# Four-layer graph network: attention, graph convolutions, hyperbolic layers

A Trainium2 kernel in raw Bass, and a series of changes to it. Each change is traced through the code, then its result is given.

One core runs five engine programs in a block, ordered across engines by semaphores and within an engine by drains and some semaphores. SP loads the adjacency in units through four slots, ACT turns them into bytes and SP transposes them into `adj_t`; meanwhile PE forms attention scores and Pool and DVE split the exponentials into half-precision parts for the products. Four layers follow in eight chunks of four 128-row blocks: PE aggregates and applies weights into PSUM, ACT evacuates and computes Relu, squares, Ln and Tanh, Pool takes powers and roots and adds the layer 1 bias and the self-loops, and DVE does most of the rest. In the last layer DVE builds the exponential map in small columns of `hyp`, adds the result to `x`, and SP stores each chunk on `x_done`. Scratch views such as `tmp`, `hs`, `v0`, `act_junk` and `g_f` overlay buffers of the attention phase.

## The inputs

The reference program's inputs, by name, type and shape:

~~~text
x: float32 [4096, 128]
adj: float32 [4096, 4096]
L0_gnn_t: float32 []
L0_gnn_alpha: float32 []
L0_gnn_beta: float32 []
L1_gnn_kernel: float32 [128, 128]
L1_gnn_bias: float32 [128]
L1_gnn_beta: float32 [4096]
L2_gnn_W: float32 [128, 128]
L2_gnn_b: float32 [128]
L3_gnn_embed: float32 [128, 128]
L3_gnn_layer: float32 [256, 128]
L3_gnn_embed_bias: float32 [128]
L3_gnn_layer_bias: float32 [128]
~~~

## The kernel

This version passes the check below. Parts that the changes do not touch are left out, as marked.

~~~python
from contextlib import ExitStack
import concourse.bass as bass
from concourse import mybir
F32, F16 = mybir.dt.float32, mybir.dt.float16
U8, U16, F8 = mybir.dt.uint8, mybir.dt.uint16, mybir.dt.float8e4
ALU, ACT = mybir.AluOpType, mybir.ActivationFunctionType
N, D = 4096, 128
P = 128
NB = N // P
NP = NB // 2
BC = 4
NCH = NB // BC
CW = BC * P
HALF = N // 2
NG = 4
GB = NB // NG
RING = 4
PAIRS = NP * NCH
BANKS = 3
DUO_BANKS = 9
CAST_AHEAD = 10
EXTRA_CAST_AT = (40, 72)
SLOTS = 4
UNIT = N // 4
TPU = UNIT // 2 // P
UPC = 4 * BC
SUM_AT = [6, 8, 10, 12, 14]
HD_AT = [7, 9, 11, 13, 15]
LOW_AT = [9, 11, 13, 15]
FILL_AT = [27, 28, 29, 30]
TAIL_AT = [1, 2, 4, 5]
DEGREES_AT = {(4, 8): (0, 4), (6, 8): (4, 7), (7, 4): (7, 8)}
ROOT_AT = {(4, 9): 0, (4, 11): 1, (4, 13): 2, (5, 1): 3, (6, 9): 4, (6, 11): 5, (6, 13): 6,
           (7, 5): 7}
H_SCALE = 4096.0
U_SCALE = 16384.0
B_SCALE = 16.0
A_BYTE = 64.0
A_VALUE = 2.0
E_SHIFT = 10.0
LN_EPS, COS_EPS, EPS = 1e-5, 1e-8, 1e-7
MAX_TANH = 1.0 - 1e-6
QUARTERS = ([(0, q) for q in range(7)] + [(1, q) for q in range(7)] + [(0, 7), (1, 7)]
# ... lines 44 to 52 left out
W_AFTER = (W_0, W_1, [15, 20, 29, 35, 46, 51, 61, 67], [24, 26, 33, 35, 42, 49, 57, 64])
T_AFTER = ((), (), [20, 25, 37, 41, 53, 57, 69, 73], ())
V_AFTER = tuple([t + 1 for t in ts] for ts in T_AFTER)
def program(nc, x_in, adj, alpha, beta, l1_kernel, l1_bias, l1_beta, l2_w, l2_b, embed, layer,
            embed_bias, layer_bias, out):
    ctx = ExitStack()
    with ctx:
        def sb(name, shape, dt=F32):
            return ctx.enter_context(nc.sbuf_tensor(name, shape, dt))
        def sem(name):
            return ctx.enter_context(nc.semaphore(name))
# ... lines 64 to 68 left out
        LO, HI = 0, 1
# ... lines 70 to 85 left out
        g_f = ez[:, 2:4, :].rearrange("p a (b f) -> p (a b) f", f=D)
        ep = e_parts[:, :, :, :].rearrange("p a r n -> p (a r n)")
        hs = ep[:, 0:2 * CW].rearrange("p (b r f) -> p b r f", r=2, f=D)
        v0 = ep[:, 2 * CW:6 * CW].bitcast(F32).rearrange("p (b f) -> p b f", f=D)
        act_junk = ep[:, 6 * CW:8 * CW].bitcast(F32).rearrange("p (b f) -> p b f", f=D)
        tmp = bytes8[:, 0, :].bitcast(F32).rearrange("p (b f) -> p b f", f=D)
        ht_sb = bytes8[:, 1, :].bitcast(F32)
        h0f = adj_t[:, :, (NCH - 1) * CW:].bitcast(F32).rearrange("p c (t f) -> p c t f", t=2)
        u0f = adj_t[:, :, 5 * CW:6 * CW].bitcast(F32).rearrange("p c (t f) -> p c t f", t=2)
        att_sb = sb("att_sb", [P, BC, D + 1])
        kernel_sb = sb("kernel_sb", [D, D])
        w_sb = sb("w_sb", [D, D])
        embed_top = sb("embed_top", [D, 2, D])
# ... lines 99 to 118 left out
        PB = 2 * BC
        hyp = att_sb[:, :, :].rearrange("p b f -> p (b f)")[:, 0:26 * PB].rearrange(
            "p (n b) -> p n b", b=PB)
        (n_h, l_h, v_sq, n_v, v_y, a_c, b_c, at_n, at_o, at_t, at_u, at_l, at_w, th_q, th,
         th_a, th_x, x2, a_sq, n_a, n_h2, cat_sq, n_cat, tq, h2_sq, r_a) = (
            hyp[:, n, :] for n in range(26))
        ps_s = ctx.enter_context(nc.psum_tensor("ps_s", [P, 4, CW], F32))
        ps_acc = ctx.enter_context(nc.psum_tensor("ps_acc", [P, 2, CW], F32))
        ps_t = ctx.enter_context(nc.psum_tensor("ps_t", [P, 2, CW], F32))
        score_banks = (ps_s[:, 0:2, :], ps_s[:, 2:4, :], ps_t[:, :, :])
        def bank_of(p):
            return p % 2 if p < DUO_BANKS else p % BANKS
        stage4 = stage[:, :, :].rearrange("p a (b n) -> p (a b) n", b=2)
        bytes4 = bytes8[:, :, :].rearrange("p a (b n) -> p (a b) n", b=2)
        def unit_of(n):
            return n // UPC * BC + n % BC, n % UPC // BC
        att_acc = ps_acc[:, :, :].rearrange("p k (b f) -> p (k b) f", b=2)
        w_out = ps_s[:, 0, :].rearrange("p (b f) -> p b f", f=D)
        w_out2 = ps_s[:, :, :].rearrange("p (a r) (b f) -> p a r b f", r=2, f=D)
        prep_out2 = ps_s[:, 2:4, :].rearrange("p a (b r f) -> p (a b) r f", b=2, r=2)
        names = ("params_in stored cast_done ident_ok sig_e col_ok stats_ok "
                 "rstd_ok scale_ok relu_ok hi_ok sq_ok norm_ok split0_ok u_ok ut_ps "
                 "ut_hi_ok ut_ok s_done z_done exp_done ehi_done elo_done e_used acc_free "
                 "pow_in pow_ok hd_sum hd_hi hd_ok agg_done agg_out agg_turned w_done l_stats "
                 "l_rstd l_scale l_relu l_split ht_ps ht_out prep_done bias_in hw_out x_done "
                 "h_sq_in n_h_ok v_sq_in n_v_ok h2_sq_in n_h2_ok a_sq_in n_a_ok cat_sq_in "
                 "n_cat_ok tanh_in tanh_out ln_in ln_out h2_ok v_ok v_out split_g loop_in loop_out beta_split beta_in "
                 "x_less x_att").split()
        adj_in = [sem(f"adj_in{n}") for n in range(SLOTS)]
        adj_turned = [sem(f"adj_turned{n}") for n in range(SLOTS)]
        x_loaded = [sem(f"x_loaded{n}") for n in range(NG)]
        (params_in, stored, cast_done, ident_ok, sig_e, col_ok, stats_ok,
         rstd_ok, scale_ok, relu_ok, hi_ok, sq_ok, norm_ok, split0_ok, u_ok, ut_ps,
         ut_hi_ok, ut_ok, s_done, z_done, exp_done, ehi_done, elo_done, e_used, acc_free,
         pow_in, pow_ok, hd_sum, hd_hi, hd_ok, agg_done, agg_out, agg_turned, w_done, l_stats,
         l_rstd, l_scale, l_relu, l_split, ht_ps, ht_out, prep_done, bias_in, hw_out, x_done,
         h_sq_in, n_h_ok, v_sq_in, n_v_ok, h2_sq_in, n_h2_ok, a_sq_in, n_a_ok, cat_sq_in,
         n_cat_ok, tanh_in, tanh_out, ln_in, ln_out, h2_ok, v_ok, v_out, split_g, loop_in, loop_out,
         beta_split,
         beta_in, x_less, x_att) = (
            sem(n) for n in names)
        adj_rows = adj.rearrange("(c p t) n -> p c t n", p=P, t=2)
        x_view = x_in.rearrange("(c p t) f -> p c t f", p=P, t=2)
        out_view = out.rearrange("(c p t) f -> p c t f", p=P, t=2)
        N_PARAMS = 12
        def parts_of(buf):
            return h_c if buf else h_a[:, :, :, 0:D]
        PAIR = slice(0, PB)
        def part_cut(pars):
            return slice(BC * pars[0], BC * (pars[-1] + 1))
        def hd_of(m):
            return hd_f[:, m % 2, :].rearrange("p (b f) -> p b f", f=D)
        def pairs(ap):
            return ap.rearrange("p (c t) f -> p c t f", t=2)
        block = ctx.enter_context(nc.Block())
        @block.sync
        def _(sp):
            for s in (w_done, l_split):
                sp.sem_inc(s, 1)
            for n in range(NG):
                sp.dma_start(x[:, GB * n:GB * (n + 1), :].rearrange("p (c t) f -> p c t f", t=2),
                             x_view[:, GB // 2 * n:GB // 2 * (n + 1), :, :]
                             ).then_inc(x_loaded[n], 16)
            def load_unit(n):
                rows, cq = unit_of(n)
                sp.dma_start(stage4[:, n % SLOTS, :],
                             adj_rows[:, rows // 2, rows % 2, cq * UNIT:(cq + 1) * UNIT]
                             ).then_inc(adj_in[n % SLOTS], 16)
            def turn_unit(n):
                rows, cq = unit_of(n)
                sp.dma_start_transpose(adj_t[:, TPU * cq:TPU * (cq + 1), P * rows:P * (rows + 1)],
                                       bytes4[:, n % SLOTS, :].bitcast(U16)
                                       ).then_inc(adj_turned[n % SLOTS], 16)
            for n in range(SLOTS):
                load_unit(n)
            for n in range(UPC * NCH):
                sp.wait_ge(cast_done, n + 1)
                if n + SLOTS < UPC * NCH:
                    load_unit(n + SLOTS)
                turn_unit(n)
            for m in range(NCH):
                sp.wait_ge(beta_split, m + 1)
                for n in range(2):
                    sp.dma_start_transpose(
                        beta_t[:, BC * m + 2 * n:BC * m + 2 * n + 2, :, :]
                        .rearrange("p k r i -> p (k r) i").bitcast(U16),
                        hs[:, 2 * n:2 * n + 2, :, :].rearrange("p b r f -> p (b r f)")
                        .bitcast(U16)).then_inc(beta_in, 16)
            with sp.Fori(0, NCH) as m:
                sp.wait_ge(x_done, m + 1)
                sp.dma_start(out_view[:, ds(2 * m, 2), :, :], pairs(x[:, ds(BC * m, BC), :])
                             ).then_inc(stored, 16)
            sp.wait_ge(stored, 16 * NCH)
        @block.gpsimd
        def _(pool):
# ... lines 214 to 226 left out
            def power(col, e):
                return g.tensor_tensor(col, col, e.broadcast_to(col.shape), ALU.pow)
            def rstd0(n):
                pool.wait_ge(stats_ok, n + 1)
                power(rs0[:, GB * n:GB * (n + 1)], neg_half).then_inc(rstd_ok, 1)
            def norm_u(n):
                pool.wait_ge(sq_ok, n + 1)
                power(norm0[:, GB * n:GB * (n + 1)], neg_half).then_inc(norm_ok, 1)
            def high_h(q):
                pool.wait_ge(relu_ok, q + 1)
                dst = h_a[:, BC * q:BC * (q + 1), :, 0:D].rearrange(
                    "p (c t) r f -> p c t r f", t=2)
                g.tensor_copy(dst[:, :, :, HI, :], h0f[:, 2 * q:2 * q + 2]).then_inc(hi_ok, 1)
            def low_h(q):
                pool.wait_ge(hi_ok, q + 1)
                dst = h_a[:, BC * q:BC * (q + 1), :, 0:D].rearrange(
                    "p (c t) r f -> p c t r f", t=2)
                g.tensor_tensor(dst[:, :, :, LO, :], h0f[:, 2 * q:2 * q + 2], dst[:, :, :, HI, :],
                                ALU.subtract).then_inc(split0_ok, 1)
            def high_pair(p):
                pool.wait_ge(exp_done, p + 1)
                if p >= 2:
                    pool.wait_ge(e_used, 2 * p - 2)
                for at in (2 * p % RING, 2 * p % RING + 1):
                    g.tensor_copy(e_parts[:, HI, at, :], ez[:, at, :]).then_inc(ehi_done, 1)
            def root_degree(c):
                pool.wait_ge(pow_in, 1 if c < 4 else 2 if c < 7 else 3)
                power(dis[:, BC * c:BC * (c + 1)], neg_half).then_inc(pow_ok, 1)
# ... lines 255 to 289 left out
            def rstd(at):
                pool.wait_ge(l_stats, at + 1)
                power(ve, neg_half).then_inc(l_rstd, 1)
            def root(src, dst, ready, done, count):
                pool.wait_ge(ready, count)
                g.tensor_tensor(dst, src, half.broadcast_to(dst.shape), ALU.pow).then_inc(done, 1)
            def of_chunk(cols, par):
                return cols[:, BC * par:BC * (par + 1)]
            with pool.Fori(0, NCH) as m:
                rstd(m)
                pool.wait_ge(l_relu, m + 1)
                g.tensor_tensor(x[:, ds(BC * m, BC), :], x[:, ds(BC * m, BC), :],
                                l1_bias_bc.unsqueeze(1).broadcast_to([P, BC, D]), ALU.add
                                ).then_inc(bias_in, 1)
            def self_loops(m, op, done):
                for b in range(BC):
                    k = BC * m + b
                    own = adj_f8[:, k // 2, P * k:P * (k + 1), k % 2]
                    last = g.tensor_tensor(own, own, ident16x2[:, :], op, saturate=False)
                last.then_inc(done, 1)
# ... lines 310 to 312 left out
                self_loops(m, ALU.add, loop_in)
            def root_h(m, par):
                root(sq_h[:, ds(BC * m, BC)], of_chunk(n_h, par), h_sq_in, n_h_ok, m + 1)
            def root_v(at, par):
                root(of_chunk(v_sq, par), of_chunk(n_v, par), v_sq_in, n_v_ok, at + 1)
            def roots_of_pair(i):
                for par in (0, 1):
                    root_v(2 * i + par, par)
                for par in (0, 1):
                    pool.wait_ge(agg_done, 2 * NCH + 2 * i + par + 1)
                    self_loops(2 * i + par, ALU.subtract, loop_out)
                for par in (0, 1):
                    root(of_chunk(h2_sq, par), of_chunk(n_h2, par), h2_sq_in, n_h2_ok,
                         2 * i + par + 1)
            for m in (0, 1):
                rstd(2 * NCH + m)
                root_h(m, m)
            for i in range(NCH // 2 - 1):
# ... lines 331 to 334 left out
            roots_of_pair(NCH // 2 - 1)
            def roots_of_part(i, pars, k):
                for par in pars:
                    root(of_chunk(a_sq, par), of_chunk(n_a, par), a_sq_in, n_a_ok,
# ... lines 339 to 348 left out
        def _(act):
            a = nc.scalar
            one = lambda v: v.rearrange("(a n) -> a n", a=1).broadcast_to([P, v.shape[0]])
            for dst, src in ((alpha_c, one(alpha)), (beta_c, one(beta)),
# ... lines 353 to 356 left out
                             (eb_bc, one(embed_bias)), (lb_bc, one(layer_bias))):
                act.dma_start(dst, src).then_inc(params_in, 16)
            act.dma_start(l1b.rearrange("p (c t) -> p c t", t=2),
                          l1_beta.rearrange("(c p t) -> p c t", p=P, t=2)).then_inc(params_in, 16)
            def cast_unit(n):
                rows, cq = unit_of(n)
                act.wait_ge(adj_in[n % SLOTS], (n // SLOTS + 1) * 16)
                if n >= SLOTS:
                    act.wait_ge(adj_turned[n % SLOTS], n // SLOTS * 16)
                a.activation(bytes4[:, n % SLOTS, :], stage4[:, n % SLOTS, :], ACT.Copy,
                             scale=A_BYTE, accum_out=deg_parts[:, rows, cq:cq + 1]
                             ).then_inc(cast_done, 1)
            def relu_quarter(q):
                if q % 2 == 0:
                    act.wait_ge(scale_ok, q + 2)
                for k in range(BC * q, BC * (q + 1)):
                    last = a.activation(h0f[:, k // 2, k % 2, :], x[:, k, :], ACT.Relu,
                                        bias=nb0[:, k:k + 1], scale=rs0[:, k:k + 1])
                last.then_inc(relu_ok, 1)
            def put_ut(q):
                act.wait_ge(ut_ps, q + 1)
                a.activation(u_t[:, HI, CW * q:CW * (q + 1)], ps_t[:, q % 2, :], ACT.Copy
                             ).then_inc(ut_hi_ok, 1)
# ... lines 380 to 444 left out
            for p in range(9, PAIRS):
                exp_pair(p)
                for _ in range(2 if p in EXTRA_CAST_AT else 1):
                    if unit == UPC * (NCH - 1):
                        act.wait_ge(x_less, NCH)
                    if unit < UPC * NCH:
                        cast_unit(unit)
# ... lines 452 to 454 left out
            for m in range(len(HD_AT), NCH):
                high_hd(m)
            def agg_evac(at, bank):
                act.wait_ge(agg_done, at + 1)
                act.wait_ge(w_done, at + 1)
                a.activation(agg_sb, bank, ACT.Copy,
                             scale=1.0 / (H_SCALE * A_VALUE)).then_inc(agg_out, 1)
            def relu_chunk(m, at):
                act.wait_ge(l_scale, at + 1)
                act.wait_ge(l_split, at + 1)
                for b in range(BC):
                    last = a.activation(hf[:, b, :], x[:, ds(BC * m + b, 1), :]
                                        .rearrange("p a f -> p (a f)"), ACT.Relu,
                                        bias=nb[:, b:b + 1], scale=rs[:, b:b + 1])
                last.then_inc(l_relu, 1)
            def ht_evac(at):
                act.wait_ge(ht_ps, at + 1)
                a.activation(ht_sb, ps_t[:, 0, :], ACT.Copy, scale=1.0 / H_SCALE
                             ).then_inc(ht_out, 1)
            def layer0_chunk(m, bank):
                agg_evac(m, bank)
                relu_chunk(m, m)
            act.wait_ge(s_done, PAIRS)
            act.wait_ge(pow_in, 4)
            for m in (0, 1):
                layer0_chunk(m, ps_t[:, m, :])
# ... lines 481 to 483 left out
            with act.Fori(0, NCH // 2) as i:
                for par in range(2):
                    relu_chunk(2 * i + par, NCH + 2 * i + par)
            def squares(src, dst, scale=1.0, ready=None, count=0):
                act.drain()
                if ready is not None:
                    act.wait_ge(ready, count)
                for b in range(BC):
                    last = a.activation(act_junk[:, b, :], src(b), ACT.Square, scale=scale,
                                        accum_out=dst(b))
                return last
            def squares_h(m):
                squares(lambda b: hf[:, b, :], lambda b: sq_h[:, ds(BC * m + b, 1)],
                        scale=1.0 / H_SCALE).then_inc(h_sq_in, 1)
            def prep_evac(m, par):
                act.wait_ge(prep_done, m + 1)
                a.activation(v0[:, BC * par:BC * (par + 1), :], prep_out2[:, :, 0, :], ACT.Copy
                             ).then_inc(v_out, 1)
                squares(lambda b: prep_out2[:, b, 0, :],
                        lambda b: v_sq[:, BC * par + b:BC * par + b + 1]).then_inc(v_sq_in, 1)
                a.activation(hw[:, ds(BC * m, BC), :], prep_out2[:, :, 1, :], ACT.Copy
                             ).then_inc(hw_out, 1)
            def ln_step(k, cut=PAIR):
                act.wait_ge(ln_in, k)
                a.activation(at_l[:, cut], at_u[:, cut], ACT.Ln).then_inc(ln_out, 1)
            def tanh_step(k, src, cut=PAIR):
                act.wait_ge(tanh_in, k)
                a.activation(th[:, cut], src, ACT.Tanh).then_inc(tanh_out, 1)
            def squares_h2(i):
                for par in range(2):
                    squares(lambda b: g_f[:, BC * par + b, :],
                            lambda b: h2_sq[:, BC * par + b:BC * par + b + 1],
                            ready=h2_ok, count=2 * i + par + 1
                            ).then_inc(h2_sq_in, 1)
            agg_evac(2 * NCH, ps_acc[:, 0, :])
            relu_chunk(0, 2 * NCH)
            squares_h(0)
            agg_evac(2 * NCH + 1, ps_acc[:, 1, :])
            ht_evac(0)
            relu_chunk(1, 2 * NCH + 1)
            squares_h(1)
            prep_evac(0, 0)
            with act.Fori(0, NCH // 2 - 1) as i:
                m = 2 * i + 2
                ht_evac(m - 1)
                ln_step(2 * i + 1)
                prep_evac(m - 1, 1)
                tanh_step(i + 1, n_v)
                agg_evac(2 * NCH + m, ps_acc[:, 0, :])
                squares_h2(i)
                ln_step(2 * i + 2)
                agg_evac(2 * NCH + m + 1, ps_acc[:, 1, :])
                relu_chunk(m, 2 * NCH + m)
                squares_h(m)
                ht_evac(m)
                relu_chunk(m + 1, 2 * NCH + m + 1)
                squares_h(m + 1)
                prep_evac(m, 0)
# ... lines 542 to 548 left out
            def layer3_part(i, pars, k):
                banks = (ps_acc[:, 0, :], ps_acc[:, 1, :], ps_t[:, 1, :], ps_t[:, 0, :])
                for par in pars:
                    agg_evac(3 * NCH + 2 * i + par, banks[(2 * i + par) % 4])
                    squares(lambda b: w_out2[:, par, 1, b, :],
                            lambda b: a_sq[:, BC * par + b:BC * par + b + 1],
                            ready=agg_turned, count=2 * i + par + 1
                            ).then_inc(a_sq_in, 1)
                cut = part_cut(pars)
                tanh_step(NCH // 2 + 2 * k + 1, n_a[:, cut], cut)
                a.activation(ln_first, half, ACT.Ln)
                for par in pars:
                    squares(lambda b: v0[:, BC * par + b, :],
                            lambda b: v_sq[:, BC * par + b:BC * par + b + 1],
                            ready=v_ok, count=2 * i + par + 1
                            ).then_inc(v_sq_in, 1)
                ln_step(NCH + k + 1, cut)
                tanh_step(NCH // 2 + 2 * k + 2, n_v[:, cut], cut)
            for i in range(NCH // 2 - 2):
                layer3_part(i, (0, 1), i)
            for n in range(4):
                layer3_part(NCH // 2 - 2 + n // 2, (n % 2,), NCH // 2 - 2 + n)
        @block.vector
        def _(dve):
            v = nc.vector
            def stats0(n):
# ... lines 575 to 581 left out
                v.tensor_scalar(rs0[:, GB * n:GB * (n + 1)], mv0[:, GB * n:GB * (n + 1), 1],
                                LN_EPS, None, ALU.add).then_inc(stats_ok, 1)
            def scale0(n):
                g = slice(GB * n, GB * (n + 1))
# ... lines 586 to 598 left out
            def norm0_in(n):
                g = slice(GB * n, GB * (n + 1))
                dve.drain()
                v.tensor_scalar(norm0[:, g], sq_h[:, g], COS_EPS * COS_EPS,
                                (H_SCALE / U_SCALE) ** 2, ALU.max, ALU.mult).then_inc(sq_ok, 1)
            norm_pairs = norm0.rearrange("p (c t) -> p c t", t=2)
            def scale_u(q):
                dve.wait_ge(norm_ok, q // 2 + 1)
                cs = slice(2 * q, 2 * q + 2)
                v.tensor_tensor(u0f[:, cs], h0f[:, cs], norm_pairs[:, cs, :].unsqueeze(3)
                                .broadcast_to([P, 2, 2, D]), ALU.mult).then_inc(u_ok, 1)
            def low_ut(q):
                dve.wait_ge(ut_hi_ok, q + 1)
                cols_q = slice(CW * q, CW * (q + 1))
                v.tensor_tensor(u_t[:, LO, cols_q], ps_t[:, q % 2, :], u_t[:, HI, cols_q],
                                ALU.subtract).then_inc(ut_ok, 1)
            def x_minus_h(c, blocks):
                v.scalar_tensor_tensor(pairs(x[:, blocks, :]), h0f[:, c, :, :], x_coef,
                                       pairs(x[:, blocks, :]), ALU.mult, ALU.add
                                       ).then_inc(x_less, 1)
# ... lines 619 to 643 left out
            def low_pair(p):
                for g_s in (2 * p, 2 * p + 1):
                    dve.wait_ge(ehi_done, g_s + 1)
                    v.tensor_tensor(e_parts[:, LO, g_s % RING, :], ez[:, g_s % RING, :],
                                    e_parts[:, HI, g_s % RING, :], ALU.subtract
                                    ).then_inc(elo_done, 1)
# ... lines 650 to 680 left out
            def low_hd(m):
                dve.wait_ge(hd_hi, m + 1)
                dst = h_c[:, BC * m:BC * (m + 1), :, :]
                v.tensor_tensor(dst[:, :, LO, :], hd_of(m), dst[:, :, HI, :], ALU.subtract
                                ).then_inc(hd_ok, 1)
# ... lines 686 to 767 left out
                low_hd(m)
                if m + 2 < NCH:
                    sum_hd(m + 2)
            dve.drain()
            for n, (y, y2) in enumerate(((eb_bc, y2_embed), (lb_bc, y2_layer))):
                v.scalar_tensor_tensor(g_f[:, n, :], y, 1.0, y, ALU.mult, ALU.mult, accum_out=y2)
            v.tensor_scalar(beta2, l1b, B_SCALE / H_SCALE, None, ALU.mult)
            dve.drain()
            v.tensor_scalar(d2, deg, 1.0 / A_BYTE, 1.0, ALU.mult, ALU.add).then_inc(pow_in, 1)
            v.scalar_tensor_tensor(inv_deg, deg, 1.0 / A_BYTE, l1b, ALU.mult, ALU.add)
            dve.drain()
            v.reciprocal(inv_deg, inv_deg)
            dve.drain()
            v.tensor_scalar(inv_deg, inv_deg, 1.0 / B_SCALE, None, ALU.mult)
            dve.drain()
            def update_x(col, src, m):
                for b in range(BC):
                    xb = x[:, ds(BC * m + b, 1), :].rearrange("p a f -> p (a f)")
                    v.scalar_tensor_tensor(xb, src[:, b, :], col[:, ds(BC * m + b, 1)], xb,
                                           ALU.mult, ALU.add)
                dve.drain()
            def norm_stats(m):
# ... lines 790 to 795 left out
                dve.drain()
                v.tensor_scalar(ve, mv[:, :, 1], LN_EPS, None, ALU.add).then_inc(l_stats, 1)
            def norm_scale(L, m):
                dve.wait_ge(l_rstd, NCH * L + m + 1)
                if L == 1:
                    v.scalar_tensor_tensor(rs, ve, H_SCALE, d2[:, ds(BC * m, BC)],
# ... lines 802 to 805 left out
                v.scalar_tensor_tensor(nb, mv[:, :, 0], -1.0, rs, ALU.mult, ALU.mult
                                       ).then_inc(l_scale, 1)
            def split(dst, src, done):
                v.tensor_copy(dst[:, :, HI, :], src)
                dve.drain()
                v.tensor_tensor(dst[:, :, LO, :], src, dst[:, :, HI, :], ALU.subtract
                                ).then_inc(done, 1)
            def split_h(L, m):
                dve.wait_ge(l_relu, NCH * L + m + 1)
                split(hs if L == 2 else parts_of(L % 2)[:, ds(BC * m, BC), :, :], hf, l_split)
            dve.wait_ge(pow_ok, NCH + 1)
            h_a0 = parts_of(0)
            def layer0_step(m, first=False):
                dve.wait_ge(w_done, m + 2)
                update_x(dis, w_out, m)
                norm_stats(m)
                norm_scale(0, m)
                dve.wait_ge(l_relu, m + 1)
                hm = h_a0[:, ds(BC * m, BC), :, :]
                v.tensor_copy(hm[:, :, HI, :], hf)
# ... lines 826 to 828 left out
                v.tensor_tensor(hm[:, :, LO, :], hf, hm[:, :, HI, :], ALU.subtract
                                ).then_inc(l_split, 1)
                if not first:
                    dve.wait_ge(beta_in, 32 * m)
                split(hs, tmp, beta_split)
            layer0_step(0, True)
# ... lines 835 to 844 left out
            def layer1_step(m, par):
                beta_add(m, ps_acc[:, par, :])
                dve.wait_ge(w_done, NCH + m + 2)
                dve.wait_ge(bias_in, m + 1)
                update_x(inv_deg, w_out, m)
                norm_stats(m)
                norm_scale(1, m)
                split_h(1, m)
            dve.wait_ge(beta_in, 32 * NCH)
            with dve.Fori(0, NCH // 2) as i:
                for par in range(2):
                    layer1_step(2 * i + par, par)
            def atanh_begin(n, factor, cut=PAIR, between=lambda step: None):
                v.tensor_scalar(at_n[:, cut], n[:, cut], EPS, MAX_TANH, ALU.max, ALU.min)
                v.tensor_scalar(n[:, cut], n[:, cut], EPS, None, ALU.max)
                dve.drain()
                v.tensor_scalar(at_o[:, cut], at_n[:, cut], -1.0, 1.0, ALU.mult, ALU.add)
                dve.drain()
                v.reciprocal(at_o[:, cut], at_o[:, cut])
                dve.drain()
                v.scalar_tensor_tensor(at_t[:, cut], at_n[:, cut], 2.0, at_o[:, cut], ALU.mult,
                                       ALU.mult)
                dve.drain()
                v.tensor_scalar(at_u[:, cut], at_t[:, cut], 1.0, None, ALU.add).then_inc(ln_in, 1)
                between(0)
                dve.drain()
                v.scalar_tensor_tensor(at_w[:, cut], at_u[:, cut], -1.0, n[:, cut], ALU.add,
                                       ALU.mult)
                between(1)
                dve.drain()
                v.reciprocal(at_w[:, cut], at_w[:, cut])
                between(2)
                dve.drain()
                v.scalar_tensor_tensor(at_w[:, cut], at_t[:, cut], 0.5 * factor, at_w[:, cut],
                                       ALU.mult, ALU.mult)
                between(3)
                dve.drain()
            def atanh_end(dst, k, cut=PAIR):
                dve.wait_ge(ln_out, k)
                v.tensor_tensor(dst[:, cut], at_l[:, cut], at_w[:, cut], ALU.mult)
                dve.drain()
            def dot(y, b, spare):
                v.scalar_tensor_tensor(spare, v0[:, b, :], 1.0, y, ALU.mult, ALU.mult,
                                       accum_out=v_y[:, b:b + 1])
            def dot_with(y, ready, count):
                for par in (0, 1):
                    dve.wait_ge(ready, count + par + 1)
                    for b in range(BC * par, BC * (par + 1)):
                        dot(y, b, tmp[:, b % BC, :])
                    dve.drain()
            def exp_map_add(scale, y2, at, k_tanh, pars=(0, 1)):
                cut = part_cut(pars)
                dve.wait_ge(n_v_ok, at + pars[-1] + 1)
                v.tensor_tensor(n_v[:, cut], n_v[:, cut], scale[:, cut], ALU.mult)
                dve.drain()
                v.tensor_scalar(n_v[:, cut], n_v[:, cut], EPS, None, ALU.max).then_inc(tanh_in, 1)
                dve.drain()
                v.reciprocal(th_q[:, cut], n_v[:, cut])
                dve.drain()
                v.tensor_tensor(th_q[:, cut], th_q[:, cut], scale[:, cut], ALU.mult)
                dve.drain()
                dve.wait_ge(tanh_out, k_tanh)
                v.tensor_tensor(th_q[:, cut], th_q[:, cut], th[:, cut], ALU.mult)
                dve.drain()
                v.scalar_tensor_tensor(th_a[:, cut], v_y[:, cut], 2.0, th_q[:, cut], ALU.mult,
                                       ALU.mult)
                v.tensor_tensor(th_x[:, cut], v_sq[:, cut], th_q[:, cut], ALU.mult)
                dve.drain()
                v.tensor_scalar(a_c[:, cut], th_a[:, cut], 1.0, None, ALU.add)
                v.tensor_tensor(x2[:, cut], th_x[:, cut], th_q[:, cut], ALU.mult)
                dve.drain()
                v.scalar_tensor_tensor(b_c[:, cut], x2[:, cut], y2, a_c[:, cut], ALU.mult, ALU.add)
                v.scalar_tensor_tensor(th_q[:, cut], a_c[:, cut], y2, th_q[:, cut], ALU.add,
                                       ALU.mult)
                v.tensor_scalar(x2[:, cut], x2[:, cut], -1.0, 1.0, ALU.mult, ALU.add)
                dve.drain()
                v.tensor_scalar(b_c[:, cut], b_c[:, cut], EPS, None, ALU.max)
                dve.drain()
                v.reciprocal(b_c[:, cut], b_c[:, cut])
                dve.drain()
                v.tensor_tensor(a_c[:, cut], th_q[:, cut], b_c[:, cut], ALU.mult)
                v.tensor_tensor(b_c[:, cut], b_c[:, cut], x2[:, cut], ALU.mult)
                dve.drain()
            def layer2_x(m):
                dve.wait_ge(w_done, 2 * NCH + m + 2)
                for b in range(BC):
                    v.scalar_tensor_tensor(tmp[:, b, :], w_out[:, b, :],
# ... lines 932 to 937 left out
            def embed_begin(i):
# ... lines 939 to 946 left out
                for b in range(PB):
                    last = v.scalar_tensor_tensor(g_f[:, b, :], v0[:, b, :], a_c[:, b:b + 1],
                                                  g_f[:, b, :], ALU.mult, ALU.add)
                    if b % BC == BC - 1:
                        last.then_inc(h2_ok, 1)
            def log_begin(i):
                dve.wait_ge(n_h2_ok, 2 * i + 2)
                atanh_begin(n_h2, H_SCALE)
            def log_end(i, par):
                cut = slice(BC * par, BC * (par + 1))
                v.tensor_tensor(g_f[:, cut, :], g_f[:, cut, :], l_h[:, cut].unsqueeze(2)
                                .broadcast_to([P, BC, D]), ALU.mult)
                dve.drain()
                split(parts_of(0)[:, ds(BC * (2 * i + par), BC), :, :], g_f[:, cut, :], split_g)
# ... lines 961 to 976 left out
                split_h(2, m + 1)
            embed_begin(NCH // 2 - 1)
            log_begin(NCH // 2 - 1)
            atanh_end(l_h, NCH)
            log_end(NCH // 2 - 1, 0)
            log_end(NCH // 2 - 1, 1)
            def layer3_part(i, pars, k):
                cut = part_cut(pars)
                blocks = range(BC * pars[0], BC * (pars[-1] + 1))
                dve.wait_ge(n_a_ok, 2 * i + pars[-1] + 1)
                v.tensor_scalar(n_a[:, cut], n_a[:, cut], EPS, None, ALU.max
                                ).then_inc(tanh_in, 1)
                dve.drain()
                v.reciprocal(r_a[:, cut], n_a[:, cut])
                dve.drain()
                dve.wait_ge(tanh_out, NCH // 2 + 2 * k + 1)
                v.tensor_tensor(tq[:, cut], th[:, cut], r_a[:, cut], ALU.mult)
                dve.drain()
                v.tensor_tensor(cat_sq[:, cut], tq[:, cut], a_sq[:, cut], ALU.mult)
                dve.drain()
                v.tensor_tensor(cat_sq[:, cut], cat_sq[:, cut], tq[:, cut], ALU.mult)
                dve.drain()
                v.tensor_tensor(cat_sq[:, cut], cat_sq[:, cut],
                                sq_h[:, ds(PB * i + cut.start, len(blocks))], ALU.add
                                ).then_inc(cat_sq_in, 1)
                dve.wait_ge(w_done, 3 * NCH + 2 * i + pars[-1] + 2)
                for b in blocks:
                    last = v.scalar_tensor_tensor(v0[:, b, :], w_out2[:, b // BC, 0, b % BC, :],
                                                  tq[:, b:b + 1],
                                                  hw[:, ds(PB * i + b, 1), :]
                                                  .rearrange("p a f -> p (a f)"),
                                                  ALU.mult, ALU.add)
                    if b % BC == BC - 1:
                        last.then_inc(v_ok, 1)
                dve.drain()
                dve.wait_ge(n_cat_ok, k + 1)
                dve.wait_ge(v_ok, 2 * i + pars[-1] + 1)
                def dots(step):
                    for par in pars:
                        dot(lb_bc, BC * par + step, g_f[:, BC * par + step, :])
                atanh_begin(n_cat, 1.0, cut, dots)
                atanh_end(l_h, NCH + k + 1, cut)
                exp_map_add(l_h, y2_layer, NCH + 2 * i, NCH // 2 + 2 * k + 2, pars)
                for par in pars:
                    for b in range(BC * par, BC * (par + 1)):
                        xb = x[:, ds(PB * i + b, 1), :].rearrange("p a f -> p (a f)")
                        v.scalar_tensor_tensor(xb, lb_bc, b_c[:, b:b + 1], xb, ALU.mult, ALU.add)
                    dve.drain()
                    for b in range(BC * par, BC * (par + 1)):
                        xb = x[:, ds(PB * i + b, 1), :].rearrange("p a f -> p (a f)")
                        last = v.scalar_tensor_tensor(xb, v0[:, b, :], a_c[:, b:b + 1], xb,
                                                      ALU.mult, ALU.add)
                    last.then_inc(x_done, 1)
            with dve.Fori(0, NCH // 2 - 2) as i:
                layer3_part(i, (0, 1), i)
            for n in range(4):
                layer3_part(NCH // 2 - 2 + n // 2, (n % 2,), NCH // 2 - 2 + n)
        @block.tensor
        def _(pe):
            t = nc.tensor
            pe.wait_ge(ident_ok, 10)
            def turn_u(q):
                pe.wait_ge(u_ok, q + 1)
                if q >= 2:
                    pe.wait_ge(ut_ok, q - 1)
                for k in range(BC * q, BC * (q + 1)):
                    last = t.transpose(ps_t[:, q % 2, P * (k % BC):P * (k % BC + 1)],
                                       u0f[:, k // 2, k % 2, :], ident32)
                last.then_inc(ut_ps, 1)
            def scores(p):
                c = p // NP
                before = [o for o in range(max(0, p - BANKS), p) if bank_of(o) == bank_of(p)]
                if before:
                    pe.wait_ge(exp_done, before[-1] + 1)
                if p < NP:
                    pe.wait_ge(ut_ok, NCH if bank_of(p) == 2 else 2 * (p % NP) // BC + 1)
                for k in (2 * (p % NP), 2 * (p % NP) + 1):
                    for n, (rj, ri) in enumerate(((HI, HI), (HI, LO), (LO, HI))):
# ... lines 1055 to 1059 left out
            def att_products(g_s):
                c, s = g_s // NB, g_s % NB
                if c == 0 and s % BC == 0:
                    pe.wait_ge(split0_ok, s // BC + 1)
                if c and s == 0:
                    pe.wait_ge(acc_free, 2 * c)
                pe.wait_ge(elo_done, g_s + 1)
                for b in range(BC):
                    for n, (re, rh) in enumerate(((HI, HI), (HI, LO), (LO, HI))):
# ... lines 1069 to 1075 left out
            def att_pair(p):
                att_products(2 * p)
                att_products(2 * p + 1)
# ... lines 1079 to 1106 left out
            def aggregate(L, c, q):
# ... lines 1108 to 1128 left out
                if c < (4 if L == 3 else 2):
                    ready, n = ((hd_ok, 0), (l_split, 1), (l_split, NCH + 1), (split_g, 0))[L]
                    pe.wait_ge(ready, n + q + 1)
                if L >= 2 and q == c:
                    pe.wait_ge((loop_in, loop_out)[L - 2], c + 1)
                for k in range(BC * q, BC * (q + 1)):
                    for r in (LO, HI):
# ... lines 1136 to 1141 left out
            for p in range(NP * (NCH - 1), PAIRS):
                if p + BANKS < PAIRS:
                    scores(p + BANKS)
                for g_s in (2 * p, 2 * p + 1):
                    att_products(g_s)
                    if g_s % NB in FILL_AT:
                        aggregate(0, *QUARTERS_0[FILL_AT.index(g_s % NB)])
            pe.wait_ge(params_in, 16 * N_PARAMS)
            def weights(L, m):
                at = NCH * L + m
                pe.wait_ge(agg_out, at + 1)
                if L < 3:
                    if at:
                        pe.wait_ge(l_stats, at)
                    for b in range(BC):
                        block_t = agg_sb[:, P * b:P * (b + 1)]
# ... lines 1158 to 1162 left out
                else:
                    if m == 0:
                        pe.wait_ge(l_stats, 3 * NCH)
                    elif m == 1:
                        pe.wait_ge(hw_out, NCH)
                    else:
                        pe.wait_ge(v_ok, m - 1)
                    for b in range(BC):
                        last = t.transpose(w_out2[:, m % 2, 1, b, :],
                                           agg_sb[:, P * b:P * (b + 1)], ident32)
                    last.then_inc(agg_turned, 1)
                    for b in range(BC):
                        last = t.matmul(w_out2[:, m % 2, 0, b, :], agg_sb[:, P * b:P * (b + 1)],
                                        layer_bot, start=True, stop=True)
                last.then_inc(w_done, 1)
            def turn_h(L, m):
                pe.wait_ge(l_split, NCH * L + m + 2)
                for b in range(BC):
                    for r in (LO, HI):
                        last = t.matmul(ps_t[:, 0, P * b:P * (b + 1)], hs[:, b, r, :], ident16[:, :],
                                        start=(r == LO), stop=(r == HI))
                last.then_inc(ht_ps, 1)
            def prepare(L, m):
                pe.wait_ge(ht_out, m + 1)
                for b in range(BC):
                    last = t.matmul(prep_out2[:, b, :, :], ht_sb[:, P * b:P * (b + 1)],
                                    embed_top[:, :, :], start=True, stop=True)
                last.then_inc(prep_done, 1)
            def small_steps(L, idx):
                for steps, after in ((weights, W_AFTER), (turn_h, T_AFTER), (prepare, V_AFTER)):
                    for m, at in enumerate(after[L]):
                        if at == idx:
                            steps(L, m)
# ... lines 1196 to 1204 left out
_INS = ["x", "adj", "L0_gnn_alpha", "L0_gnn_beta", "L1_gnn_kernel", "L1_gnn_bias", "L1_gnn_beta",
        "L2_gnn_W", "L2_gnn_b", "L3_gnn_embed", "L3_gnn_layer", "L3_gnn_embed_bias",
        "L3_gnn_layer_bias"]
def kernel(**inputs):
# ... lines 1209 to 1213 left out
    for n in _INS:
# ... lines 1215 to 1217 left out
        args.append(nc.dram_tensor(f"in_{n}", v.shape, mybir.dt.from_np(v.dtype),
                                   kind="ExternalInput").ap())
    out = nc.dram_tensor("out_0", (N, D), F32, kind="ExternalOutput").ap()
# ... lines 1221 to 1224 left out
~~~

## The check

Each version is built for the chip and then run in the instruction-level simulator with its race detector on. The run must end, and the outputs must be finite and agree with the reference within bounds. A version can fail by a data race (a PSUM bank conflict among them), a semaphore race, a deadlock, NaN or inf, wrong values, a read of memory that it has not written, or a refusal by the build. The simulator fills memory that was never written with NaN and refuses most reads of bytes that still belong to an earlier tile.

## Change 1, to the kernel above

~~~diff
--- before.py
+++ after.py
@@ -883,14 +883,14 @@
                 dve.wait_ge(ln_out, k)
                 v.tensor_tensor(dst[:, cut], at_l[:, cut], at_w[:, cut], ALU.mult)
                 dve.drain()
-            def dot(y, b, spare):
-                v.scalar_tensor_tensor(spare, v0[:, b, :], 1.0, y, ALU.mult, ALU.mult,
+            def dot(y, b):
+                v.scalar_tensor_tensor(tmp[:, b % BC, :], v0[:, b, :], 1.0, y, ALU.mult, ALU.mult,
                                        accum_out=v_y[:, b:b + 1])
             def dot_with(y, ready, count):
                 for par in (0, 1):
                     dve.wait_ge(ready, count + par + 1)
                     for b in range(BC * par, BC * (par + 1)):
-                        dot(y, b, tmp[:, b % BC, :])
+                        dot(y, b)
                     dve.drain()
             def exp_map_add(scale, y2, at, k_tanh, pars=(0, 1)):
                 cut = part_cut(pars)
@@ -1013,7 +1013,7 @@
                 dve.wait_ge(v_ok, 2 * i + pars[-1] + 1)
                 def dots(step):
                     for par in pars:
-                        dot(lb_bc, BC * par + step, g_f[:, BC * par + step, :])
+                        dot(lb_bc, BC * par + step)
                 atanh_begin(n_cat, 1.0, cut, dots)
                 atanh_end(l_h, NCH + k + 1, cut)
                 exp_map_add(l_h, y2_layer, NCH + 2 * i, NCH // 2 + 2 * k + 2, pars)
~~~

The change drops the `spare` argument of `dot`, so the elementwise output goes to `tmp[:, b % BC, :]` in the last layer too, where it went to `g_f`. Two things are to be checked: whether two writes of one `tmp` block within a `dots` step are ordered when `pars` is `(0, 1)`, and whether no other engine uses the bytes of `tmp` during `layer3_part`.

In the `Fori` trips `pars` is `(0, 1)`, so one `dots(step)` call issues `dot(lb_bc, step)` and then `dot(lb_bc, 4 + step)`, since `BC` is 4. Both have `b % BC` equal to `step`, so both write `tmp[:, step, :]`; of their outputs only the `v_y` columns differ. The `dve.drain()` lines of `atanh_begin` stand after each `between` call, not between the two instructions inside it. The Trainium skill, page "VectorE: DVE Perf Modes", states that the flush between DVE ops is no data-visibility fence. The first `dots(0)` of the first trip therefore writes block 0 twice, for `v_y` columns 0 and 4, with no drain or wait between the writes.

On the other engines, `ht_sb` is `bytes8[:, 1, :]`, the other half from `tmp`, and ACT's `layer3_part` writes `agg_sb`, `act_junk`, `th`, `at_l`, `ln_first` and accumulator columns. That place holds.

`exp_map_add` takes only `v_y` from these products, so on a chip the mixed scratch would reach no output. The detector's rule is broken by two unordered DVE writes of `bytes8`.

Verdict: it fails with a data race.

Result: the version failed with a data race.

~~~text
RaceCondition: Single-core race (core 0)
WRITE(bytes8) without proper synchronization with prior op WRITE(bytes8) which is DVE instruction #1345, but this WRITE is only synchronized with DVE instructions through #1343.
Prior Instruction I-5088 : DVE TensorScalarPtr out=[dt.float32@bytes8_set:[[1024, 128], [1, 128]], dt.float32@att_sb_set+32:[[516, 128], [1, 1]]] in=[dt.float32@e_parts_set+512:[[2048, 128], [1, 128]], 1, dt.float32@bias_bc_set+384:[[512, 128], [1, 128]]] op0=AluOpType.mult reverse0=False op1=AluOpType.mult reverse1=False apply_transpose=False is_tensor_scalar_addr=False is_scalar_tensor_tensor=True is_tensor_tensor_scan=False negate_second_output=False 
[cut]
~~~

## Change 2, to the kernel above

This one passes the check and is taken as given; a later change starts from it.

~~~diff
--- before.py
+++ after.py
@@ -34,6 +34,7 @@
            (7, 5): 7}
 H_SCALE = 4096.0
 U_SCALE = 16384.0
+W_SCALE = 64.0
 B_SCALE = 16.0
 A_BYTE = 64.0
 A_VALUE = 2.0
@@ -89,7 +90,7 @@
         v0 = ep[:, 2 * CW:6 * CW].bitcast(F32).rearrange("p (b f) -> p b f", f=D)
         act_junk = ep[:, 6 * CW:8 * CW].bitcast(F32).rearrange("p (b f) -> p b f", f=D)
         tmp = bytes8[:, 0, :].bitcast(F32).rearrange("p (b f) -> p b f", f=D)
-        ht_sb = bytes8[:, 1, :].bitcast(F32)
+        ht = bytes8[:, 1, :].bitcast(F16).rearrange("p (b r i) -> p b r i", b=BC, r=2)
         h0f = adj_t[:, :, (NCH - 1) * CW:].bitcast(F32).rearrange("p c (t f) -> p c t f", t=2)
         u0f = adj_t[:, :, 5 * CW:6 * CW].bitcast(F32).rearrange("p c (t f) -> p c t f", t=2)
         att_sb = sb("att_sb", [P, BC, D + 1])
@@ -122,6 +123,8 @@
         (n_h, l_h, v_sq, n_v, v_y, a_c, b_c, at_n, at_o, at_t, at_u, at_l, at_w, th_q, th,
          th_a, th_x, x2, a_sq, n_a, n_h2, cat_sq, n_cat, tq, h2_sq, r_a) = (
             hyp[:, n, :] for n in range(26))
+        embed16 = att_sb[:, :, :].rearrange("p b f -> p (b f)")[:, 26 * PB:26 * PB + 2 * D].bitcast(
+            F16).rearrange("p (r a f) -> p r a f", r=2, a=2)
         ps_s = ctx.enter_context(nc.psum_tensor("ps_s", [P, 4, CW], F32))
         ps_acc = ctx.enter_context(nc.psum_tensor("ps_acc", [P, 2, CW], F32))
         ps_t = ctx.enter_context(nc.psum_tensor("ps_t", [P, 2, CW], F32))
@@ -140,7 +143,7 @@
                  "rstd_ok scale_ok relu_ok hi_ok sq_ok norm_ok split0_ok u_ok ut_ps "
                  "ut_hi_ok ut_ok s_done z_done exp_done ehi_done elo_done e_used acc_free "
                  "pow_in pow_ok hd_sum hd_hi hd_ok agg_done agg_out agg_turned w_done l_stats "
-                 "l_rstd l_scale l_relu l_split ht_ps ht_out prep_done bias_in hw_out x_done "
+                 "l_rstd l_scale l_relu l_split ht_ps ht_out embed_ok prep_done bias_in hw_out x_done "
                  "h_sq_in n_h_ok v_sq_in n_v_ok h2_sq_in n_h2_ok a_sq_in n_a_ok cat_sq_in "
                  "n_cat_ok tanh_in tanh_out ln_in ln_out h2_ok v_ok v_out split_g loop_in loop_out beta_split beta_in "
                  "x_less x_att").split()
@@ -151,7 +154,7 @@
          rstd_ok, scale_ok, relu_ok, hi_ok, sq_ok, norm_ok, split0_ok, u_ok, ut_ps,
          ut_hi_ok, ut_ok, s_done, z_done, exp_done, ehi_done, elo_done, e_used, acc_free,
          pow_in, pow_ok, hd_sum, hd_hi, hd_ok, agg_done, agg_out, agg_turned, w_done, l_stats,
-         l_rstd, l_scale, l_relu, l_split, ht_ps, ht_out, prep_done, bias_in, hw_out, x_done,
+         l_rstd, l_scale, l_relu, l_split, ht_ps, ht_out, embed_ok, prep_done, bias_in, hw_out, x_done,
          h_sq_in, n_h_ok, v_sq_in, n_v_ok, h2_sq_in, n_h2_ok, a_sq_in, n_a_ok, cat_sq_in,
          n_cat_ok, tanh_in, tanh_out, ln_in, ln_out, h2_ok, v_ok, v_out, split_g, loop_in, loop_out,
          beta_split,
@@ -469,8 +472,8 @@
                 last.then_inc(l_relu, 1)
             def ht_evac(at):
                 act.wait_ge(ht_ps, at + 1)
-                a.activation(ht_sb, ps_t[:, 0, :], ACT.Copy, scale=1.0 / H_SCALE
-                             ).then_inc(ht_out, 1)
+                a.activation(ht.rearrange("p b r i -> p (b r i)"), ps_t[:, 0, :].bitcast(F16),
+                             ACT.Copy).then_inc(ht_out, 1)
             def layer0_chunk(m, bank):
                 agg_evac(m, bank)
                 relu_chunk(m, m)
@@ -497,12 +500,14 @@
                         scale=1.0 / H_SCALE).then_inc(h_sq_in, 1)
             def prep_evac(m, par):
                 act.wait_ge(prep_done, m + 1)
-                a.activation(v0[:, BC * par:BC * (par + 1), :], prep_out2[:, :, 0, :], ACT.Copy
-                             ).then_inc(v_out, 1)
+                back = 1.0 / (H_SCALE * W_SCALE)
+                a.activation(v0[:, BC * par:BC * (par + 1), :], prep_out2[:, :, 0, :], ACT.Copy,
+                             scale=back).then_inc(v_out, 1)
                 squares(lambda b: prep_out2[:, b, 0, :],
-                        lambda b: v_sq[:, BC * par + b:BC * par + b + 1]).then_inc(v_sq_in, 1)
-                a.activation(hw[:, ds(BC * m, BC), :], prep_out2[:, :, 1, :], ACT.Copy
-                             ).then_inc(hw_out, 1)
+                        lambda b: v_sq[:, BC * par + b:BC * par + b + 1],
+                        scale=back).then_inc(v_sq_in, 1)
+                a.activation(hw[:, ds(BC * m, BC), :], prep_out2[:, :, 1, :], ACT.Copy,
+                             scale=back).then_inc(hw_out, 1)
             def ln_step(k, cut=PAIR):
                 act.wait_ge(ln_in, k)
                 a.activation(at_l[:, cut], at_u[:, cut], ACT.Ln).then_inc(ln_out, 1)
@@ -771,8 +776,12 @@
             dve.drain()
             for n, (y, y2) in enumerate(((eb_bc, y2_embed), (lb_bc, y2_layer))):
                 v.scalar_tensor_tensor(g_f[:, n, :], y, 1.0, y, ALU.mult, ALU.mult, accum_out=y2)
+            v.tensor_scalar(embed16[:, HI, :, :], embed_top[:, :, :], W_SCALE, None, ALU.mult)
             v.tensor_scalar(beta2, l1b, B_SCALE / H_SCALE, None, ALU.mult)
             dve.drain()
+            v.scalar_tensor_tensor(embed16[:, LO, :, :], embed_top[:, :, :], W_SCALE,
+                                   embed16[:, HI, :, :], ALU.mult, ALU.subtract
+                                   ).then_inc(embed_ok, 1)
             v.tensor_scalar(d2, deg, 1.0 / A_BYTE, 1.0, ALU.mult, ALU.add).then_inc(pow_in, 1)
             v.scalar_tensor_tensor(inv_deg, deg, 1.0 / A_BYTE, l1b, ALU.mult, ALU.add)
             dve.drain()
@@ -1177,16 +1186,19 @@
                 last.then_inc(w_done, 1)
             def turn_h(L, m):
                 pe.wait_ge(l_split, NCH * L + m + 2)
+                turned = ps_t[:, 0, :].bitcast(F16).rearrange("p (b r i) -> p b r i", b=BC, r=2)
                 for b in range(BC):
                     for r in (LO, HI):
-                        last = t.matmul(ps_t[:, 0, P * b:P * (b + 1)], hs[:, b, r, :], ident16[:, :],
-                                        start=(r == LO), stop=(r == HI))
+                        last = t.transpose(turned[:, b, r, :], hs[:, b, r, :], ident16[:, :])
                 last.then_inc(ht_ps, 1)
             def prepare(L, m):
                 pe.wait_ge(ht_out, m + 1)
+                if m == 0:
+                    pe.wait_ge(embed_ok, 1)
                 for b in range(BC):
-                    last = t.matmul(prep_out2[:, b, :, :], ht_sb[:, P * b:P * (b + 1)],
-                                    embed_top[:, :, :], start=True, stop=True)
+                    for n, (rh, rw) in enumerate(((HI, HI), (HI, LO), (LO, HI))):
+                        last = t.matmul(prep_out2[:, b, :, :], ht[:, b, rh, :],
+                                        embed16[:, rw, :, :], start=(n == 0), stop=(n == 2))
                 last.then_inc(prep_done, 1)
             def small_steps(L, idx):
                 for steps, after in ((weights, W_AFTER), (turn_h, T_AFTER), (prepare, V_AFTER)):
~~~

## Change 3, on top of change 2

~~~diff
--- before.py
+++ after.py
@@ -319,11 +319,11 @@
             def root_v(at, par):
                 root(of_chunk(v_sq, par), of_chunk(n_v, par), v_sq_in, n_v_ok, at + 1)
             def roots_of_pair(i):
-                for par in (0, 1):
-                    root_v(2 * i + par, par)
+                root_v(2 * i, 0)
                 for par in (0, 1):
                     pool.wait_ge(agg_done, 2 * NCH + 2 * i + par + 1)
                     self_loops(2 * i + par, ALU.subtract, loop_out)
+                root_v(2 * i + 1, 1)
                 for par in (0, 1):
                     root(of_chunk(h2_sq, par), of_chunk(n_h2, par), h2_sq_in, n_h2_ok,
                          2 * i + par + 1)
@@ -561,7 +561,6 @@
                             ).then_inc(a_sq_in, 1)
                 cut = part_cut(pars)
                 tanh_step(NCH // 2 + 2 * k + 1, n_a[:, cut], cut)
-                a.activation(ln_first, half, ACT.Ln)
                 for par in pars:
                     squares(lambda b: v0[:, BC * par + b, :],
                             lambda b: v_sq[:, BC * par + b:BC * par + b + 1],
~~~

The change moves `root_v(2 * i + 1, 1)` behind the `self_loops` subtractions in `roots_of_pair` and removes the `Ln` activation into `ln_first` from ACT's `layer3_part`. Two things are to be checked: whether the `agg_done` counts awaited before `self_loops` can be reached without the `n_v_ok` increment now behind them, and whether no later step needs what that activation wrote to `ln_first`.

The two `agg_done` waits ask for `2 * NCH + 2 * i + 1` and one more. The moved `root_v` waits for `v_sq_in` at `2 * i + 2`, raised by `prep_evac(2 * i + 1, 1)`. That needs `prepare`, `ht_evac`, `turn_h`, `split_h` and `relu_chunk` of chunk `2 * i + 1`, and ACT's stream puts this `relu_chunk` behind `agg_evac(2 * NCH + 2 * i + 1, ...)`, which waits for `agg_done` at `2 * NCH + 2 * i + 2`. Both awaited counts thus stand before `root_v` could start in either order, and no circle forms. The subtractions still follow their chunk's `agg_done`, and layer 3 still waits for `loop_out`.

The removed activation carried no wait and no increment, so no count moves, and no printed line reads `ln_first`. `squares` right behind it opens with `act.drain()`. The logarithm that `atanh_end` multiplies is `at_l`, which `ln_step` computes from `at_u` with its own `ACT.Ln`. The Trainium skill, page "ScalarE: Activation LUTs", states that the back end places a table load before every activation that needs one, so `ln_step` still gets its table without the earlier `Ln`.

Verdict: it passes the check.

Result: the version passed the check.

## Change 4, on top of change 3

~~~diff
--- before.py
+++ after.py
@@ -145,7 +145,7 @@
                  "pow_in pow_ok hd_sum hd_hi hd_ok agg_done agg_out agg_turned w_done l_stats "
                  "l_rstd l_scale l_relu l_split ht_ps ht_out embed_ok prep_done bias_in hw_out x_done "
                  "h_sq_in n_h_ok v_sq_in n_v_ok h2_sq_in n_h2_ok a_sq_in n_a_ok cat_sq_in "
-                 "n_cat_ok tanh_in tanh_out ln_in ln_out h2_ok v_ok v_out split_g loop_in loop_out beta_split beta_in "
+                 "n_cat_ok tanh_in tanh_out ln_in ln_out h2_ok v_ok v_out split_g a_ok av_ok loop_in loop_out beta_split beta_in "
                  "x_less x_att").split()
         adj_in = [sem(f"adj_in{n}") for n in range(SLOTS)]
         adj_turned = [sem(f"adj_turned{n}") for n in range(SLOTS)]
@@ -156,7 +156,8 @@
          pow_in, pow_ok, hd_sum, hd_hi, hd_ok, agg_done, agg_out, agg_turned, w_done, l_stats,
          l_rstd, l_scale, l_relu, l_split, ht_ps, ht_out, embed_ok, prep_done, bias_in, hw_out, x_done,
          h_sq_in, n_h_ok, v_sq_in, n_v_ok, h2_sq_in, n_h2_ok, a_sq_in, n_a_ok, cat_sq_in,
-         n_cat_ok, tanh_in, tanh_out, ln_in, ln_out, h2_ok, v_ok, v_out, split_g, loop_in, loop_out,
+         n_cat_ok, tanh_in, tanh_out, ln_in, ln_out, h2_ok, v_ok, v_out, split_g, a_ok, av_ok,
+         loop_in, loop_out,
          beta_split,
          beta_in, x_less, x_att) = (
             sem(n) for n in names)
@@ -528,7 +529,7 @@
             relu_chunk(1, 2 * NCH + 1)
             squares_h(1)
             prep_evac(0, 0)
-            with act.Fori(0, NCH // 2 - 1) as i:
+            for i in range(NCH // 2 - 1):
                 m = 2 * i + 2
                 ht_evac(m - 1)
                 ln_step(2 * i + 1)
@@ -536,8 +537,8 @@
                 tanh_step(i + 1, n_v)
                 agg_evac(2 * NCH + m, ps_acc[:, 0, :])
                 squares_h2(i)
+                agg_evac(2 * NCH + m + 1, ps_acc[:, 1, :])
                 ln_step(2 * i + 2)
-                agg_evac(2 * NCH + m + 1, ps_acc[:, 1, :])
                 relu_chunk(m, 2 * NCH + m)
                 squares_h(m)
                 ht_evac(m)
@@ -561,6 +562,7 @@
                             ).then_inc(a_sq_in, 1)
                 cut = part_cut(pars)
                 tanh_step(NCH // 2 + 2 * k + 1, n_a[:, cut], cut)
+                a.activation(ln_first, half, ACT.Ln)
                 for par in pars:
                     squares(lambda b: v0[:, BC * par + b, :],
                             lambda b: v_sq[:, BC * par + b:BC * par + b + 1],
@@ -568,6 +570,12 @@
                             ).then_inc(v_sq_in, 1)
                 ln_step(NCH + k + 1, cut)
                 tanh_step(NCH // 2 + 2 * k + 2, n_v[:, cut], cut)
+                if len(pars) == 1:
+                    act.wait_ge(a_ok, k - NCH // 2 + 3)
+                    for b in range(BC):
+                        last = a.activation(act_junk[:, b, :], v0[:, BC * pars[0] + b, :], ACT.Copy,
+                                            scale=a_c[:, BC * pars[0] + b:BC * pars[0] + b + 1])
+                    last.then_inc(av_ok, 1)
             for i in range(NCH // 2 - 2):
                 layer3_part(i, (0, 1), i)
             for n in range(4):
@@ -988,6 +996,15 @@
             atanh_end(l_h, NCH)
             log_end(NCH // 2 - 1, 0)
             log_end(NCH // 2 - 1, 1)
+            def part_end(i, par, k):
+                v.drain().then_inc(a_ok, 1)
+                for b in range(BC * par, BC * (par + 1)):
+                    xb = x[:, ds(PB * i + b, 1), :].rearrange("p a f -> p (a f)")
+                    v.scalar_tensor_tensor(xb, lb_bc, b_c[:, b:b + 1], xb, ALU.mult, ALU.add)
+                dve.drain()
+                dve.wait_ge(av_ok, k - NCH // 2 + 3)
+                xc = x[:, ds(PB * i + BC * par, BC), :]
+                v.tensor_tensor(xc, xc, act_junk, ALU.add).then_inc(x_done, 1)
             def layer3_part(i, pars, k):
                 cut = part_cut(pars)
                 blocks = range(BC * pars[0], BC * (pars[-1] + 1))
@@ -1025,6 +1042,9 @@
                 atanh_begin(n_cat, 1.0, cut, dots)
                 atanh_end(l_h, NCH + k + 1, cut)
                 exp_map_add(l_h, y2_layer, NCH + 2 * i, NCH // 2 + 2 * k + 2, pars)
+                if len(pars) == 1:
+                    part_end(i, pars[0], k)
+                    return
                 for par in pars:
                     for b in range(BC * par, BC * (par + 1)):
                         xb = x[:, ds(PB * i + b, 1), :].rearrange("p a f -> p (a f)")
~~~

The change has ACT scale `v0` by `a_c` into `act_junk` for the four single-chunk parts, restores `ln_first`, unrolls an ACT loop and reorders `agg_evac`. Two things are to be checked: whether `a_c` is settled and unchanged while ACT's scaled copies read it, and whether `act_junk` keeps those products until the add in `part_end` has read them, given ACT's next `squares`.

`exp_map_add` ends by writing `a_c` and `b_c` and draining, and `part_end` raises `a_ok` on another drain. With `k` equal to `2 + n`, ACT waits for `a_ok` at `n + 1`, so `a_c` is settled. DVE waits for `av_ok` at `n + 1` before leaving `part_end`, so its next writes of `a_c` and `v0` follow ACT's copies. This place holds.

After part `n = 0`, ACT raises `av_ok` to 1 and goes on to part 1, with `i` 2 and `par` 1. Its `agg_evac(29, ...)` is followed by `squares`, which waits for `agg_turned` at 6 and writes `act_junk[:, b, :]`. `weights(3, 5)` raises that count after `agg_out` 30 and `v_ok` 4, and the two `Fori` trips already gave four `v_ok`.

DVE's add reads `act_junk` after four `x` updates, a drain and the `av_ok` wait. It raises only `x_done`, which SP's store awaits; DVE's next signal, `tanh_in`, stands behind `n_a_ok` 6, which needs these very squares. ACT's `Square` can thus overwrite the products in `e_parts` during the add: a data race that can corrupt `x`.

Verdict: it fails with a data race.

Result: the version failed with a data race.

~~~text
RaceCondition: Single-core race (core 0)
WRITE(e_parts) without proper synchronization with prior op READ(e_parts) which is DVE instruction #1499, but this WRITE is only synchronized with DVE instructions through #1494.
Prior Instruction I-5269 : DVE TensorTensor wait:S[av_ok]>=1 out=[dt.float32@x_set+2048:[[4096, 128], [1, 512]]] in=[dt.float32@x_set+2048:[[4096, 128], [1, 512]], dt.float32@e_parts_set+1536:[[2048, 128], [1, 512]]] op=AluOpType.add  update:S[x_done]++1
Current Instruction I-2796 : ACT Activation wait:S[agg_turned]>=6 out=[dt.float32@e_parts_set+1536:[[2048, 128], [1, 128]], dt.float32@att_sb_set+148:[[516, 128], [1, 1]]] in=[dt.float32@ps_s_set+1536:[[2048, 128], [1, 128]], 0, 1, 0] func=ActivationFunctionType.Square 
~~~
